# A change to a kernel

A Trainium2 kernel in Tile. Each change is traced through the code before it is run; then its result is given, and at the end why.

## The inputs

From the reference program:

~~~python
kernel_name = 'mk_gnn_resnorm_d4_gnn_r8_89de73'
~~~

The reference program's inputs, by name, type and shape:

~~~text
x: float32 [12500, 64]
src: int32 [200000]
dst: int32 [200000]
edge_type_33: int32 [200000]
edge_weight1: float32 [200000, 1]
L0_gnn_relation_emb: float32 [32, 64]
L1_gnn_msg_W: float32 [2, 64, 129]
L1_gnn_msg_b: float32 [2, 64]
L1_gnn_gru_Wih: float32 [2, 192, 64]
L1_gnn_gru_bih: float32 [2, 192]
L1_gnn_gru_Whh: float32 [2, 192, 64]
L1_gnn_gru_bhh: float32 [2, 192]
L2_gnn_W1_l: float32 [64, 16]
L2_gnn_b1: float32 [16]
L2_gnn_W1_r: float32 [64, 16]
L2_gnn_W2_l: float32 [16, 64]
L2_gnn_b2: float32 [64]
L2_gnn_W2_r: float32 [16, 64]
L3_gnn_W1_l: float32 [128, 64]
L3_gnn_b1: float32 [128]
L3_gnn_W1_r: float32 [128, 64]
L3_gnn_W2_l: float32 [64, 128]
L3_gnn_b2: float32 [64]
L3_gnn_W2_r: float32 [64, 128]
~~~

## The kernel

This version passes the check below. Parts that the changes do not touch are left out, as marked.

~~~python
from contextlib import ExitStack
import numpy as np
import concourse.bass as bass
import concourse.tile as tile
from concourse import mybir
from concourse.bass import ds
from concourse.masks import make_identity
from concourse._compat import with_exitstack
F32 = mybir.dt.float32
BF16 = mybir.dt.bfloat16
I32 = mybir.dt.int32
I16 = mybir.dt.int16
# ... lines 13 to 19 left out
P = 128
N = 12500
E = 200000
D = 64
NB = (N + P - 1) // P
# ... lines 25 to 28 left out
G = 7
# ... lines 30 to 43 left out
GN = 2 * P
NG = NB // 2
# ... lines 46 to 51 left out
HG = 7
# ... lines 53 to 62 left out
def general(ctx: ExitStack, tc: tile.TileContext, ins, out: bass.AP):
    nc = tc.nc
    vec, act, pool, pe = nc.vector, nc.scalar, nc.gpsimd, nc.tensor
    tt, ts, stt, copy = vec.tensor_tensor, vec.tensor_scalar, vec.scalar_tensor_tensor, vec.tensor_copy
    const = ctx.enter_context(tc.tile_pool(name="const", bufs=1))
    dram = ctx.enter_context(tc.tile_pool(name="dram", bufs=1, space=DRAM))
# ... lines 69 to 94 left out
    nc.sync.dma_start(out=t2_b, in_=ins["t2_b"].to_broadcast([P, D]))
# ... lines 96 to 99 left out
    with ExitStack() as st:
# ... lines 101 to 105 left out
        before = sp.tile([P, P], F32, name="before")
# ... lines 107 to 125 left out
        for key, other, meta, w, blk in (("src", "dst", meta_s, 4, blk_s), ("dst", "src", meta_d, 2, blk_d)):
# ... lines 127 to 160 left out
            tt(ge, tile_no.unsqueeze(2).to_broadcast([VP, VJ, NB]),
               end[:VP].unsqueeze(1).to_broadcast([VP, VJ, NB]), OP.is_ge)
# ... lines 163 to 167 left out
            slot = sp.tile([EP, EJ], F32, name="slot")
# ... lines 169 to 182 left out
            with tc.For_i(0, EJ, SCAT) as j:
# ... lines 184 to 188 left out
                for c in range(SCAT):
# ... lines 190 to 194 left out
                    done.append(s)
    keep = ctx.enter_context(tc.tile_pool(name="keep", bufs=1))
# ... lines 197 to 222 left out
    def gather(o, table, ix):
        pool.indirect_dma_start(out=o, out_offset=None, in_=table[:, :],
                                in_offset=bass.IndirectOffsetOnAxis(ap=ix, axis=0))
    def one_hot(o, col, width):
        n = col.shape[1]
        tt(o, iota_n[:, :width].unsqueeze(1).to_broadcast([P, n, width]),
           col.unsqueeze(2).to_broadcast([P, n, width]), OP.is_equal)
# ... lines 230 to 237 left out
    def add_to_blocks(ps, bt, v0, w):
        vals = blocks_of(bt, v0, DVE)
        for k in range(G):
            s = acc[:, ds(vals[k] * w, w)]
            i = tt(s, s, ps[:, k * w : (k + 1) * w], OP.add)
        used[DVE].append(i)
    def sum_rows(table, w, meta, mw, blk):
        vec.memset(acc[:, : NB * w], 0.0)
        with ExitStack() as st:
            wp = st.enter_context(tc.tile_pool(name="sum_w", bufs=4))
            pp = st.enter_context(tc.tile_pool(name="sum_p", bufs=4, space=PSUM))
            with tc.For_i(0, NT, TI) as i:
                used.clear()
                mt, bt, ix = load_tiles(wp, meta, mw, blk, i)
                for v0 in range(0, TI, G):
                    gt = wp.tile([P, G, w], F32, name="gt")
                    for k in range(G):
                        gather(gt[:, k, :], table, ix[:, v0 + k : v0 + k + 1])
                    oh = wp.tile([P, G, P], F32, name="oh")
                    one_hot(oh, mt[:, v0 : v0 + G, 1], P)
                    ps = pp.tile([P, G * w], F32, name="ps")
                    for k in range(G):
                        pe.matmul(ps[:, k * w : (k + 1) * w], oh[:, k, :], gt[:, k, :], start=True, stop=True)
                    add_to_blocks(ps, bt, v0, w)
    def layer_norm(cp, o, y):
# ... lines 263 to 266 left out
        tt(y, y, s.unsqueeze(2).to_broadcast([P, n, D]), OP.subtract)
# ... lines 268 to 273 left out
        tt(o, y, v.unsqueeze(2).to_broadcast([P, n, D]), OP.mult)
# ... lines 275 to 310 left out
    def edge_coefficients(cp, T, HS, RS, dots):
# ... lines 312 to 314 left out
        def both(a):
            return a.unsqueeze(1).to_broadcast([P, 2, SB])
# ... lines 317 to 464 left out
    def hyper_hop(table):
        w = D + 2
        vec.memset(acc, 0.0)
        with ExitStack() as st:
            wp = st.enter_context(tc.tile_pool(name="hop_w", bufs=2))
            cp = st.enter_context(tc.tile_pool(name="hop_c", bufs=1))
            pp = st.enter_context(tc.tile_pool(name="hop_p", bufs=1, space=PSUM))
            with tc.For_i(0, NT, TI) as i:
                used.clear()
                mt, bt, ix = load_tiles(wp, meta_s, 4, blk_s, i)
                for s0 in range(0, TI, SB):
                    T = wp.tile([P, SB, D + 2], F32, name="T")
                    HS = wp.tile([P, SB, HW], F32, name="HS")
                    RS = wp.tile([P, SB, D + 2], F32, name="RS")
# ... lines 479 to 481 left out
                    for g0 in range(0, SB, G):
                        v0, gs = s0 + g0, slice(g0, g0 + G)
                        for k in range(G):
                            gather(T[:, g0 + k, :], table, ix[:, v0 + k : v0 + k + 1])
# ... lines 486 to 505 left out
                        used[PE].append(m)
# ... lines 507 to 513 left out
                    for g0 in range(0, SB, G):
                        v0, gs = s0 + g0, slice(g0, g0 + G)
                        def wide(c):
                            return c[:, gs].unsqueeze(2).to_broadcast([P, G, D])
# ... lines 518 to 529 left out
                        ps = pp.tile([P, G * w], F32, name="ps", bufs=2)
                        for k in range(G):
                            pe.matmul(ps[:, k * w : (k + 1) * w], oh[:, g0 + k, :], msg[:, k, :],
                                      start=True, stop=True)
                        add_to_blocks(ps, bt, v0, w)
    for hop in range(2):
        hyper_hop(hyper_nodes())
        av = acc_of(D + 2)
        with tc.tile_pool(name="c1", bufs=2) as cp:
# ... lines 539 to 541 left out
            for c, cs in chunks():
                e = H[:, cs, 0:D]
                tt(e, av[:, cs, 0:D], d[:, cs].unsqueeze(2).to_broadcast([P, CH, D]), OP.mult)
# ... lines 545 to 551 left out
                tt(e, e, s.unsqueeze(2).to_broadcast([P, CH, D]), OP.mult)
# ... lines 553 to 563 left out
    for r in range(2):
# ... lines 565 to 569 left out
        with ExitStack() as st:
            wp = st.enter_context(tc.tile_pool(name="gru_w", bufs=2))
            pp = st.enter_context(tc.tile_pool(name="gru_p", bufs=1, space=PSUM))
            for b0, n in groups():
# ... lines 574 to 576 left out
                tt(u[:, :n, D:], cur[:, bs, 0:D], cur[:, bs, D + 1 : D + 2].to_broadcast([P, n, D]), OP.mult)
# ... lines 578 to 589 left out
                at = wp.tile([D + 1, GB, P], F32, name="at")
# ... lines 591 to 613 left out
    with ExitStack() as l2:
# ... lines 615 to 618 left out
        with ExitStack() as st:
            wp = st.enter_context(tc.tile_pool(name="s1_w", bufs=2))
            pp = st.enter_context(tc.tile_pool(name="s1_p", bufs=2, space=PSUM))
# ... lines 622 to 627 left out
                py = pp.tile([P, GB, 32], F32, name="py")
# ... lines 629 to 639 left out
        tt(h16, av[:, :, 0:16], dinv.unsqueeze(2).to_broadcast([P, NB, 16]), OP.mult)
# ... lines 641 to 646 left out
        tt(hc[:, :, 0:16], acc_of(16), dinv.unsqueeze(2).to_broadcast([P, NB, 16]), OP.mult)
        with ExitStack() as st:
            wp = st.enter_context(tc.tile_pool(name="s2_w", bufs=2))
            pp = st.enter_context(tc.tile_pool(name="s2_p", bufs=2, space=PSUM))
# ... lines 651 to 656 left out
                py = pp.tile([P, GB, D], F32, name="py")
# ... lines 658 to 667 left out
    with ExitStack() as st:
        wp = st.enter_context(tc.tile_pool(name="t_w", bufs=2))
        pp = st.enter_context(tc.tile_pool(name="t_p", bufs=2, space=PSUM))
        for b0, n in groups():
            bs = slice(b0, b0 + n)
            m = wp.tile([P, GB, D], F32, name="m")
            tt(m[:, :n, :], av[:, bs, :], dinv[:, bs].unsqueeze(2).to_broadcast([P, n, D]), OP.mult)
# ... lines 675 to 694 left out
            tt(H[:, bs, 0:D], pq[:, :n, D:], t2_b.unsqueeze(1).to_broadcast([P, n, D]), OP.add)
    sum_rows(table, D, meta_d, 2, blk_d)
    with tc.tile_pool(name="c3", bufs=2) as cp:
        for c, cs in chunks():
            t = cp.tile([P, CH, D], F32, name="t")
            tt(t, av[:, cs, :], dinv[:, cs].unsqueeze(2).to_broadcast([P, CH, D]), OP.mult)
# ... lines 701 to 717 left out
def fast(ctx: ExitStack, tc: tile.TileContext, ins, out: bass.AP, flag):
    nc = tc.nc
    vec, act, pool, pe = nc.vector, nc.scalar, nc.gpsimd, nc.tensor
    tt, ts, stt, copy = vec.tensor_tensor, vec.tensor_scalar, vec.scalar_tensor_tensor, vec.tensor_copy
    const = ctx.enter_context(tc.tile_pool(name="const", bufs=1))
    dram = ctx.enter_context(tc.tile_pool(name="dram", bufs=1, space=DRAM))
# ... lines 724 to 734 left out
    slc = const.tile([P, NG, NG], F16, name="slc")
# ... lines 736 to 738 left out
    d_rows = dram.tile([NG, NG, P], F16, name="d_rows")
    s_rows = dram.tile([NG, NG, P], F16, name="s_rows")
    l_code = dram.tile([EP * EJ], F32, name="l_code")
    l_pay = dram.tile([NPAY, EP * EJ], BF16, name="l_pay")
    with ExitStack() as st:
        sp = st.enter_context(tc.tile_pool(name="sort", bufs=1))
        begin = sp.tile([1, NG], I32, name="begin")
        with ExitStack() as pre:
            sw = pre.enter_context(tc.tile_pool(name="list", bufs=1))
# ... lines 748 to 762 left out
            at = sw.tile([1, NG], F32, name="at")
# ... lines 764 to 772 left out
            for f, k in ((0, "src"), (1, "dst")):
                lo = sw.tile([EP, EJ], I32, name=f"lo{f}")
                ts(lo, keys[k], GN - 1, None, OP.bitwise_and)
# ... lines 776 to 784 left out
        pp = st.enter_context(tc.tile_pool(name="bk_p", bufs=1, space=PSUM))
# ... lines 786 to 804 left out
        dlc = fixed("dlc", [P, NG, NG], F16)
# ... lines 806 to 808 left out
        for b in range(NG):
# ... lines 810 to 817 left out
            tt(og, iota_a, ga.unsqueeze(1).to_broadcast([P, GA, WC]), OP.is_equal)
# ... lines 819 to 836 left out
            while n > 1:
# ... lines 838 to 846 left out
            act.copy(rk, rank.unsqueeze(2).to_broadcast([P, WC, P]))
            lane = wp.tile([P, WC, P], BF16, name="lane")
            tt(lane, iota_l.unsqueeze(1).to_broadcast([P, WC, P]), rk, OP.is_equal)
            v = wp.tile([P, NPAY, NG, WC], BF16, name="v")
            vr = v.rearrange("p f a c -> p (f a) c")
            for f in range(NPAY):
                tt(v[:, f], og[:, 0:NG, :], pay[:, f, :].unsqueeze(1).to_broadcast([P, NG, WC]), OP.mult)
            po = pp.tile([P, 3, P], F32, name="po", bufs=2)
            for c in range(WC):
                for i, r in enumerate((0, 2 * NG, NPAY * NG - P)):
# ... lines 857 to 871 left out
            act.activation(slc[:, :, b], tr[:, 0, :], AF.Copy, bias=-1.0)
            act.activation(dlc[:, b, :], tr[:, 1, :], AF.Copy, bias=-1.0)
            act.copy(ws[:, :, k], tr[:, 2, :])
            if k == IG - 1:
                bs = slice(b + 1 - IG, b + 1)
                nc.sync.dma_start(out=wgt[:, :, bs], in_=ws)
                for i, r in enumerate((hr[:NG], hr[NG:], yr)):
                    nc.sync.dma_start(out=hop_rows[:, b // IG, i, :, :], in_=r)
                nc.sync.dma_start(out=d_rows[:, bs, :], in_=hr[NG:])
                nc.sync.dma_start(out=s_rows[bs, :, :].rearrange("b a p -> a b p"), in_=hr[:NG])
        nc.sync.dma_start(out=d_cols, in_=dlc)
# ... lines 883 to 913 left out
    def layer_norm(cp, o, y):
# ... lines 915 to 918 left out
        tt(y, y, s.unsqueeze(2).to_broadcast([P, n, D]), OP.subtract)
# ... lines 920 to 925 left out
        tt(o, y, v.unsqueeze(2).to_broadcast([P, n, D]), OP.mult)
# ... lines 927 to 931 left out
    hk = hops.enter_context(tc.tile_pool(name="hop_k", bufs=1))
    HE = slice(3, 3 + D)
    iota_r = hk.tile([P, GN, HG], F16, name="iota_r")
    pool.iota(iota_r, pattern=[[1, GN], [0, HG]], base=0, channel_multiplier=0, allow_small_or_imprecise_dtypes=True)
# ... lines 936 to 958 left out
        for at, by in ((NREL, NREL), (2 * NREL, NREL), (3 * NREL, 1000)):
# ... lines 960 to 962 left out
    def hyper_nodes(res):
        table = dram.tile([NP, TW], F32, name="tab_h", bufs=2)
        heads = dram.tile([NP, 3 * RW], BF16, name="heads", bufs=2)
        with tc.tile_pool(name="hn", bufs=2) as cp:
            H = cp.tile([P, NB, HN], F32, name="H", bufs=1)
            for c, cs in chunks():
                t = cp.tile([P, CH, D], F32, name="t")
                if res is None:
# ... lines 971 to 1004 left out
    def mean_direction(cp, o, t, cs):
        tt(o, t, dinv[:, cs].unsqueeze(2).to_broadcast([P, CH, D]), OP.mult)
# ... lines 1007 to 1013 left out
        tt(o, o, s.unsqueeze(2).to_broadcast([P, CH, D]), OP.mult)
    def in_order(todo):
        def part(a):
            return a.tensor.name, a.offset, a.offset + sum((n - 1) * s for s, n in a.ap[1:])
        def meet(xs, ys):
            return any(p[0] == q[0] and p[1] <= q[2] and q[1] <= p[2] for p in map(part, xs) for q in map(part, ys))
# ... lines 1020 to 1026 left out
        at, res = {}, []
        while len(res) < n:
# ... lines 1029 to 1032 left out
            res.append(todo[j][0:2])
        return res
    def edge_coefficients(cp, nn, hc, hd, t_tr):
# ... lines 1036 to 1038 left out
        def both(a):
            return a.unsqueeze(1).to_broadcast([P, 2, HT])
        def wait():
            todo.append([])
        def later(do, on_act=False):
            def record(out, *args, **kw):
                ins = [a for a in args if isinstance(a, bass.AP)]
                todo[-1].append((lambda: do(out, *args, **kw), on_act, [out], ins))
            return record
        tt, ts, stt = later(vec.tensor_tensor), later(vec.tensor_scalar), later(vec.scalar_tensor_tensor)
# ... lines 1049 to 1180 left out
    by_edge = dram.tile([NG * NS, P, GN, HG], BF16, name="by_edge")
    def hyper_hop(heads, extra, res, first):
        w = 3 * D + extra
        n_all = NG * NS
        with ExitStack() as st:
            wp = st.enter_context(tc.tile_pool(name="hop_w", bufs=2))
            cp = st.enter_context(tc.tile_pool(name="hop_c", bufs=1))
            pp = st.enter_context(tc.tile_pool(name="hop_p", bufs=2, space=PSUM))
            st.enter_context(tc.manual_schedule(engines={PE, DVE, mybir.EngineType.Activation, mybir.EngineType.Pool}))
            head, T, HS, RS, cols, coef, wx, mx, ps, gen, pm, oh = ({} for _ in range(12))
            def front(n):
                k, g = divmod(n, NS)
                if g == 0:
                    head[k] = wp.tile([P, 2, 3 * RW], BF16, name="hx")
                    nc.sync.dma_start(out=head[k], in_=rows(heads)[:, 2 * k : 2 * k + 2, :])
                    if extra:
                        wk = wp.tile([P, NG], F32, name="wk")
                        nc.sync.dma_start(out=wk, in_=wgt[:, k, :])
                        wx[k] = wp.tile([P, NG, 4], BF16, name="wx", bufs=4)
                        pool.tensor_copy(wx[k][:, :, 0], wk)
                        pool.tensor_tensor(wk, wk, wx[k][:, :, 0], OP.subtract)
                        pool.tensor_copy(wx[k][:, :, 1], wk)
                        pool.tensor_tensor(wx[k][:, :, 2], wk, wx[k][:, :, 1], OP.subtract)
                        pool.memset(wx[k][:, :, 3], 1.0)
                o = wp.tile([P, 5, HG, P], BF16, name="o", bufs=2 if first else 3)
                if first:
                    row = wp.tile([P, 3, HG, P], F16, name="row")
                    nc.sync.dma_start(out=row, in_=hop_rows[k : k + 1, g].rearrange(
                        "a f b p -> a (f b p)").to_broadcast([P, 3 * HG * P]))
                    ts(o[:, 0:2], row[:, 0:2], iota_p[:, 0:1], None, OP.is_equal)
                    ts(o[:, 2:4], row[:, 0:2], iota_p[:, 1:2], None, OP.is_equal)
                    ts(o[:, 4], row[:, 2], iota_f, None, OP.is_equal)
# ... lines 1213 to 1239 left out
            def dots(n):
                k, g = divmod(n, NS)
# ... lines 1242 to 1254 left out
                for i, o in enumerate((hd[:, 0, s], hd[:, 1, s], t_tr[:, s])):
                    vec.tensor_reduce(o, q[:, i], AX.X, OP.add)
                    yield
            def weigh_tails(n):
                k, g = divmod(n, NS)
                c = coef[k][1][:, g * HG : (g + 1) * HG].unsqueeze(2).to_broadcast([P, HG, D])
                tt(T[n][:, :, 3:], T[n][:, :, 3:], c, OP.mult)
                yield
            def weigh(n, rels):
                k, g = divmod(n, NS)
# ... lines 1265 to 1267 left out
            def add(n):
                pm[n] = pp.tile([P, HG, D], F32, name="pm")
                for i, x in enumerate((HS[n][:, :, 0:D], RS[n][:, :, 3:], T[n][:, :, 3:])):
# ... lines 1271 to 1279 left out
            def onehots(n):
                k, g = divmod(n, NS)
                s = slice(g * HG, (g + 1) * HG)
                if extra:
                    pool.tensor_copy(mx[n][:, :, 3 * D :], wx[k][:, s, :])
                oh[n] = wp.tile([P, GN, HG], BF16, name="oh", bufs=2 if first else 3)
                if first:
                    tt(oh[n], iota_r, slc[:, k, s].unsqueeze(1).to_broadcast([P, GN, HG]), OP.is_equal)
# ... lines 1288 to 1291 left out
            def scatter(n):
                k, g = divmod(n, NS)
                if g == 0:
                    ps[k] = pp.tile([P, 2, w], F32, name="ps", bufs=1)
                for t in range(HG):
                    for q in range(2):
                        pe.matmul(ps[k][:, q, :], oh[n][:, q * P : (q + 1) * P, t], mx[n][:, t, :],
                                  start=g + t + q == 0, stop=g * HG + t == HT - 1, skip_group_check=True)
                del mx[n], pm[n], oh[n]
            def finish(k):
                parts = wp.tile([P, 2, w], F32, name="parts", bufs=1)
                act.copy(parts, ps[k])
# ... lines 1304 to 1310 left out
                if extra:
# ... lines 1312 to 1318 left out
            def phases(k, waits, limit):
                todo, c = gen[k]
                n = 0
                while todo and n < limit:
                    if not todo[0]:
                        todo.pop(0)
# ... lines 1325 to 1331 left out
                    do, on_act = todo[0].pop(0)
                    if on_act:
                        behind.append(do)
# ... lines 1335 to 1344 left out
            for s in range(n_all + lag_m + 3):
# ... lines 1346 to 1348 left out
                def more():
                    if fr is not None:
                        next(fr, None)
# ... lines 1352 to 1355 left out
                if has(lag_w):
                    bulk.append(weigh_tails(s - lag_w))
                if has(lag_m):
                    bulk.append(onehots(s - lag_m))
                if has(lag_d):
                    bulk.append(dots(s - lag_d))
                if has(lag_m + 2) and (s - lag_m - 2) % NS == NS - 1:
                    bulk.append(finish((s - lag_m - 2) // NS))
                bulk = chain(*bulk)
                k, g = divmod(s - lag_d - NS, NS)
                if 0 <= k < NG and g < len(PLAN):
                    if g == 0:
                        gen[k] = edge_coefficients(cp, *cols[k])
                    for _ in phases(k, *PLAN[g]):
                        next(bulk, None)
                for _ in bulk:
                    pass
                more()
                if has(lag_m):
                    less(s - lag_m, 0)
                if has(lag_w):
                    weigh(s - lag_w, 0)
                if has(lag_m):
                    part(s - lag_m, 1)
                more()
                if has(lag_m):
                    less(s - lag_m, 1)
                if has(lag_w):
                    weigh(s - lag_w, 1)
                if has(lag_m):
                    part(s - lag_m, 2)
                for do in behind:
                    do()
                more()
                if has(lag_m + 1):
                    scatter(s - lag_m - 1)
                if has(lag_w):
                    add(s - lag_w)
            assert not (gen or pm or mx or HS)
    res = None
    for hop in range(2):
        table, heads = hyper_nodes(res)
        res = dram.tile([NP, D], F32, name="res", bufs=2)
        hyper_hop(heads, 0 if hop else 4, res, hop == 0)
        if hop == 0:
            ts(dinv, wc[:, :, 1], 1.0, None, OP.max)
            vec.reciprocal(dinv, dinv)
    hops.close()
    keep = ctx.enter_context(tc.tile_pool(name="keep", bufs=1))
    def weights(name, shape):
        t = keep.tile(shape, F32, name=f"w_{name}")
        nc.sync.dma_start(out=t, in_=ins[name])
        return t
    msg_e = keep.tile([P, 2, D], F32, name="msg_e")
    nc.sync.dma_start(out=msg_e, in_=ins["msg_e"].rearrange("t k f -> k t f"))
    msg_n = keep.tile([XW, 2, D], F32, name="msg_n")
    nc.sync.dma_start(out=msg_n, in_=ins["msg_n"].rearrange("t k f -> k t f"))
    gru_i = keep.tile([D + 1, 2, 3 * D], F32, name="gru_i")
    nc.sync.dma_start(out=gru_i, in_=ins["gru_i"].rearrange("t k f -> k t f"))
    gru_h = keep.tile([XW, 2, 3 * D], F32, name="gru_h")
    nc.sync.dma_start(out=gru_h, in_=ins["gru_h"].rearrange("t k f -> k t f"))
    s1_w = weights("s1", [XW, 32])
    s2_w = weights("s2", [33, D])
    t1_l = weights("t1_l", [D, P])
    t1_r = weights("t1_r", [XW, P])
    t2_w = weights("t2", [P, 2 * D])
    t2_b = keep.tile([P, D], F32, name="t2_b")
    nc.sync.dma_start(out=t2_b, in_=ins["t2_b"].to_broadcast([P, D]))
    X = keep.tile([P, NB, XW], F32, name="X")
    H = keep.tile([P, NB, XW], F32, name="H")
    hc, xr = H[:, :, 0:33], H[:, :, 33:49]
    tabs = [keep.tile([P, NB, 3 * D], BF16, name=f"xs{i}") for i in range(2)]
    at_t = [keep.tile([D + 1, 2, P], F32, name=f"at{i}") for i in range(2)]
    for t in at_t:
        vec.memset(t[D : D + 1], 1.0)
    PG = 2 * HG
    iota_r = keep.tile([P, GN, PG], F16, name="iota_r")
    pool.iota(iota_r, pattern=[[1, GN], [0, PG]], base=0, channel_multiplier=0, allow_small_or_imprecise_dtypes=True)
    dlc = keep.tile([P, NG, NG], F16, name="dlc")
    nc.sync.dma_start(out=dlc, in_=d_cols)
    with tc.tile_pool(name="c1", bufs=2) as cp:
        for c, cs in chunks():
            t = cp.tile([P, CH, D], F32, name="t")
            load_x(t, c)
            e1 = cp.tile([P, CH, D], F32, name="e1")
            nc.sync.dma_start(out=e1, in_=rows(table)[:, cs, 3:])
            r = cp.tile([P, CH, D], F32, name="r")
            nc.sync.dma_start(out=r, in_=rows(res)[:, cs, :])
            e = cp.tile([P, CH, D], F32, name="e")
            mean_direction(cp, e, r, cs)
            stt(e, e1, 0.5, e, OP.mult, OP.add)
            stt(e, t, 0.25, e, OP.mult, OP.add)
            tt(t, t, e, OP.add)
            layer_norm(cp, X[:, cs, 0:D], t)
            split(cp, tabs[0][:, cs, :], X[:, cs, 0:D], D)
    copy(X[:, :, D : D + 2], wc)
    vec.memset(X[:, :, D + 2 : XW], 1.0)
    copy(H[:, :, D:XW], X[:, :, D:XW])
# ... lines 1454 to 1526 stand in the diff
            scatter(*pend.pop(0))
    def total(o, ps, w):
        vec.tensor_reduce(o, ps[:, :, 0 : 3 * w].rearrange("p h (i d) -> p h d i", i=3), AX.X, OP.add)
        yield
    def norm(o, y):
        s = wp.tile([P, 2], F32, name="n_s")
        vec.tensor_reduce(s, y, AX.X, OP.add)
        yield
        ts(s, s, 1.0 / D, None, OP.mult)
        yield
        tt(y, y, s.unsqueeze(2).to_broadcast([P, 2, D]), OP.subtract)
        yield
        q = wp.tile([P, 2, D], F32, name="n_q")
        act.activation(q, y, AF.Square)
        yield
        v = wp.tile([P, 2], F32, name="n_v")
        vec.tensor_reduce(v, q, AX.X, OP.add)
        yield
        act.activation(v, v, AF.Sqrt, bias=eps, scale=1.0 / D)
        yield
        vec.reciprocal(v, v)
        yield
        tt(o, y, v.unsqueeze(2).to_broadcast([P, 2, D]), OP.mult)
        yield
    def parts_of(o, x, w):
        act.copy(o[:, :, 0:w], x)
        yield
        r = wp.tile([P, 2, D], F32, name="sp_r")[:, :, :w]
        tt(r, x, o[:, :, 0:w], OP.subtract)
        yield
        act.copy(o[:, :, w : 2 * w], r)
        yield
        tt(o[:, :, 2 * w : 3 * w], r, o[:, :, w : 2 * w], OP.subtract)
        yield
    def pair(k):
        return slice(2 * k, 2 * k + 2)
    def mean(o, t, k):
        tt(o, t, dinv[:, pair(k)].unsqueeze(2).to_broadcast([P, 2, t.shape[2]]), OP.mult)
    def gru_node(r):
        cur = X if r == 0 else H
        def node(k, ps):
            bs = pair(k)
            u = wp.tile([P, 2, 2 * D], F32, name="u")
            yield from total(u[:, :, 0:D], ps, D)
            tt(u[:, :, D:], cur[:, bs, 0:D], cur[:, bs, D + 1 : D + 2].to_broadcast([P, 2, D]), OP.mult)
            yield
            pu = bank("n0", 1, [P, 4, P])
            for b in range(2):
                pe.transpose(pu[:, b, :], u[:, b, :], ident)
                pe.transpose(pu[:XW, 2 + b, :], cur[:, 2 * k + b, 0:XW], ident)
            yield
            ut = wp.tile([P, 2, P], F32, name="fa")
            act.copy(ut, pu[:, 0:2, :])
            vt = wp.tile([P, 2, P], F32, name="fb")[:XW]
            act.copy(vt, pu[:XW, 2:4, :])
            yield
            pa = bank("n1", 1, [D, 2, P])
            pe.matmul(pa, msg_e[:, r, :], ut, start=True, stop=False)
            pe.matmul(pa, msg_n[:, r, :], vt, start=False, stop=True)
            yield
            at = at_t[k % 2]
            act.copy(at[:D], pa)
            yield
            pg = bank("n2", 1, [P, 2, 4 * D])
            for b in range(2):
                pe.matmul(pg[:, b, 0 : 2 * D], at[:, b, :], gru_i[:, r, 0 : 2 * D], start=True, stop=False)
                pe.matmul(pg[:, b, 0 : 2 * D], vt[:, b, :], gru_h[:, r, 0 : 2 * D], start=False, stop=True)
                pe.matmul(pg[:, b, 2 * D : 3 * D], at[:, b, :], gru_i[:, r, 2 * D :], start=True, stop=True)
                pe.matmul(pg[:, b, 3 * D :], vt[:, b, :], gru_h[:, r, 2 * D :], start=True, stop=True)
                yield
            rz = wp.tile([P, 2, 2 * D], F32, name="rz")
            act.activation(rz, pg[:, :, 0 : 2 * D], AF.Sigmoid)
            yield
            c = wp.tile([P, 2, D], F32, name="c")
            tt(c, rz[:, :, 0:D], pg[:, :, 3 * D :], OP.mult)
            yield
            tt(c, c, pg[:, :, 2 * D : 3 * D], OP.add)
            yield
            act.activation(c, c, AF.Tanh)
            yield
# ... lines 1607 to 1611 left out
            if r == 0:
                tt(H[:, bs, 0:D], y, c, OP.add)
                yield
                yield from parts_of(tabs[1][:, bs, :], H[:, bs, 0:D], D)
# ... lines 1616 to 1621 left out
            pv = bank("n0", 1, [P, 2, P])
# ... lines 1623 to 1628 left out
            py = bank("n1", 1, [P, 2, 32])
# ... lines 1630 to 1636 left out
            vec.memset(tabs[0][:, bs, 48:49], 1.0)
            yield from parts_of(tabs[0][:, bs, :], hc[:, bs, 0:16], 16)
        return node
    def first_mean(k, ps):
        bs = pair(k)
        d = dinv[:, bs]
        ts(d, ps[:, :, 48], 1.0, None, OP.max)
        yield
        vec.reciprocal(d, d)
        t = wp.tile([P, 2, 16], F32, name="m16")
        yield from total(t, ps, 16)
        mean(t, t, k)
        yield
        tt(t, t, xr[:, bs, :], OP.add)
        yield
        h16 = hc[:, bs, 16:32]
        vec.tensor_relu(h16, t)
        yield
        yield from parts_of(tabs[1][:, bs, :], h16, 16)
    def second_mean(k, ps):
        bs = pair(k)
        t = wp.tile([P, 2, 16], F32, name="m16")
        yield from total(t, ps, 16)
        mean(hc[:, bs, 0:16], t, k)
        yield
        pv = bank("n0", 1, [P, 2, P])
        for b in range(2):
            pe.transpose(pv[:33, b, :], hc[:, 2 * k + b, :], ident)
        yield
        vt = wp.tile([P, 2, P], F32, name="fb")[:33]
        act.copy(vt, pv[:33])
        yield
        py = bank("n1", 1, [P, 2, D])
        for b in range(2):
            pe.matmul(py[:, b, :], vt[:, b, :], s2_w, start=True, stop=True)
        yield
        y = wp.tile([P, 2, D], F32, name="y")
        tt(y, X[:, bs, 0:D], py, OP.add)
        yield
        yield from norm(X[:, bs, 0:D], y)
        yield from parts_of(tabs[0][:, bs, :], X[:, bs, 0:D], D)
    def third_mean(k, ps):
        bs = pair(k)
        t = wp.tile([P, 2, D], F32, name="y")
        yield from total(t, ps, D)
        mean(t, t, k)
        yield
        pu = bank("n0", 1, [P, 4, P])
        for b in range(2):
            pe.transpose(pu[:D, b, :], t[:, b, :], ident)
            pe.transpose(pu[:XW, 2 + b, :], X[:, 2 * k + b, :], ident)
        yield
        mt = wp.tile([P, 2, P], F32, name="fa")[:D]
        act.copy(mt, pu[:D, 0:2, :])
        vt = wp.tile([P, 2, P], F32, name="fb")[:XW]
        act.copy(vt, pu[:XW, 2:4, :])
        yield
        ph = bank("n1", 1, [P, 2, P])
        pe.matmul(ph, t1_l, mt, start=True, stop=False)
        pe.matmul(ph, t1_r, vt, start=False, stop=True)
        yield
        ht = wp.tile([P, 2, P], F32, name="fc")
        act.activation(ht, ph, AF.Relu)
        yield
        pq = bank("n2", 1, [P, 2, P])
        for b in range(2):
            pe.matmul(pq[:, b, :], ht[:, b, :], t2_w, start=True, stop=True)
        yield
        q = wp.tile([P, 2, D], F32, name="q")
        act.copy(q, pq[:, :, 0:D])
        tt(H[:, bs, 0:D], pq[:, :, D:], t2_b.unsqueeze(1).to_broadcast([P, 2, D]), OP.add)
        yield
        yield from parts_of(tabs[1][:, bs, :], q, D)
    def last_mean(k, ps):
        bs = pair(k)
        t = wp.tile([P, 2, D], F32, name="y")
        yield from total(t, ps, D)
        mean(t, t, k)
        yield
        tt(t, t, H[:, bs, 0:D], OP.add)
        yield
        tt(t, t, X[:, bs, 0:D], OP.add)
        yield
        o = wp.tile([P, 2, D], F32, name="o_out")
        yield from norm(o, t)
        if k < NG - 1:
            nc.sync.dma_start(out=o_rows[:, bs, :], in_=o)
# ... lines 1724 to 1736 stand in the diff
    rel = f["L0_gnn_relation_emb"]
    msg_w, msg_b = f["L1_gnn_msg_W"], f["L1_gnn_msg_b"]
    rnds = msg_w.shape[0]
    swap = lambda a: np.swapaxes(a, 1, 2)
    return {
        "x": f["x"],
        "src": f["src"].reshape(EP, EJ),
        "dst": f["dst"].reshape(EP, EJ),
        "etype": f["edge_type_33"].reshape(EP, EJ),
        "eweight": f["edge_weight1"].reshape(EP, EJ),
        "rel": np.concatenate([rel[-1:], rel]),
        "msg_e": swap(msg_w[:, :, : 2 * D]),
        "msg_n": np.concatenate([zeros(rnds, D, D), swap(msg_w[:, :, 2 * D :]), msg_b[:, None, :], zeros(rnds, 1, D)], 1),
        "gru_i": np.concatenate([swap(f["L1_gnn_gru_Wih"]), f["L1_gnn_gru_bih"][:, None, :]], 1),
        "gru_h": np.concatenate([swap(f["L1_gnn_gru_Whh"]), zeros(rnds, 2, 3 * D), f["L1_gnn_gru_bhh"][:, None, :]], 1),
        "s1": np.concatenate([
            np.concatenate([f["L2_gnn_W1_l"], f["L2_gnn_W1_r"]], 1), zeros(2, 32),
            np.concatenate([zeros(1, 16), f["L2_gnn_b1"][None]], 1)]),
        "s2": np.concatenate([f["L2_gnn_W2_l"], f["L2_gnn_W2_r"], f["L2_gnn_b2"][None]]),
        "t1_l": f["L3_gnn_W1_l"].T,
        "t1_r": np.concatenate([f["L3_gnn_W1_r"].T, zeros(2, P), f["L3_gnn_b1"][None]]),
        "t2": np.concatenate([f["L3_gnn_W2_l"].T, f["L3_gnn_W2_r"].T], 1),
        "t2_b": f["L3_gnn_b2"][None],
    }
def kernel(**inputs):
    import concourse.bacc as _bacc
    from concourse.bass_utils import run_bass_kernel_spmd as _run
    nc = _bacc.Bacc("TRN2", target_bir_lowering=False, num_devices=1)
    arrays, ins = {}, {}
    for name, a in _layout(inputs).items():
        a = np.ascontiguousarray(a)
        arrays[f"in_{name}_dram"] = a
        ins[name] = nc.dram_tensor(f"in_{name}_dram", a.shape, mybir.dt.from_np(a.dtype), kind="ExternalInput").ap()
    out = nc.dram_tensor("out_0_dram", (N, D), F32, kind="ExternalOutput").ap()
    with tile.TileContext(nc) as tc:
        tile_gnn_stack(tc, ins, out)
    r = _run(nc, [arrays], core_ids=[0])
    return r.results[0]["out_0_dram"]
~~~

## The check

Each version is built for the chip and then run in the instruction-level simulator with its race detector on. The run must end, and the outputs must be finite and agree with the reference within bounds. A version can fail by a data race, a semaphore race, a deadlock, NaN or inf, wrong values, a read of memory that it has not written, or a refusal by the build. The simulator fills memory that was never written with NaN and refuses most reads of bytes that still belong to an earlier tile. Tile gives a tile its slot at its first write; tiles of one tag take their slots in the order in which the code first writes them, while other ready work may be reordered; a deadlock over slots is found when the kernel is built.

## Change 1, to the kernel above

~~~diff
--- before.py
+++ after.py
@@ -1454,73 +1454,74 @@
     wp = ctx.enter_context(tc.tile_pool(name="pass_w", bufs=2))
     pp = ctx.enter_context(tc.tile_pool(name="pass_p", bufs=1, space=PSUM))
     ctx.enter_context(tc.manual_schedule(engines={PE, DVE, mybir.EngineType.Activation, mybir.EngineType.Pool}))
+    APART = 2
     queue = []
     def bank(name, bufs, shape):
         n = int(np.prod(shape[1:]))
         t = pp.tile([P, 512], F32, name=name, bufs=bufs)[: shape[0], :n]
         return t if len(shape) == 2 else t.rearrange("p (a b) -> p a b", a=shape[1])
-    def advance(n):
-        while queue and n > 0:
-            if next(queue[0][2], queue) is queue:
-                queue.pop(0)
-            else:
-                n -= 1
-    def sum_pass(no, xs, g_rows, s_cols, w, node, rate, extra=0):
+    clock = [0]
+    def piece(e):
+        if next(e[3], queue) is queue:
+            queue.remove(e)
+    def tick():
+        clock[0] += 1
+        for e in list(queue):
+            if (clock[0] - e[2]) % APART == 0:
+                piece(e)
+    def sum_pass(no, xs, g_rows, s_cols, w, node, extra=0):
         wx = 3 * w + extra
         nj = min(HG, 512 // wx)
-        steps = [(k, j0, min(PG, NG - j0)) for k in range(NG) for j0 in range(0, NG, PG)]
-        pend, ps = [], {}
-        def prepare(k, j0, n):
+        all_tiles = NG * NG
+        rows_flat = g_rows.rearrange("k j p -> (k j p)")
+        cols_flat = s_cols.rearrange("p k j -> p (k j)")
+        steps = [(t, min(PG, all_tiles - t)) for t in range(0, all_tiles, PG)]
+        pend, ps, ready = [], {}, []
+        def prepare(t0, n):
             row = wp.tile([P, PG, P], F16, name="row")
-            nc.sync.dma_start(out=row[:, :n, :], in_=g_rows[k : k + 1, j0 : j0 + n, :].rearrange(
-                "o g p -> o (g p)").to_broadcast([P, n * P]))
+            nc.sync.dma_start(out=row[:, :n, :], in_=rows_flat[t0 * P : (t0 + n) * P].unsqueeze(0).to_broadcast([P, n * P]))
             o = wp.tile([P, 2, PG, P], BF16, name="o")
             s = wp.tile([P, GN, PG], BF16, name="s")
             ready.append((o, s))
             for q in range(2):
                 ts(o[:, q, :n, :], row[:, :n, :], iota_p[:, q : q + 1], None, OP.is_equal)
                 yield
-            tt(s[:, :, :n], iota_r[:, :, :n], s_cols[:, k, j0 : j0 + n].unsqueeze(1).to_broadcast([P, GN, n]),
+            tt(s[:, :, :n], iota_r[:, :, :n], cols_flat[:, t0 : t0 + n].unsqueeze(1).to_broadcast([P, GN, n]),
                OP.is_equal)
             yield
-        def gather(k, js, o):
+        def gather(js, o, prep):
             pg = bank("pg", 3, [P, nj, wx])
-            for t, (j, jo) in enumerate(js):
+            for t, (k, j, jo) in enumerate(js):
+                while queue and queue[0][0] < no and queue[0][1] <= j:
+                    piece(queue[0])
                 for q in range(2):
                     pe.matmul(pg[:, t, :], o[:, q, jo, :], xs[:, 2 * j + q, 0:wx], start=q == 0, stop=q == 1)
+                if t % 2 or len(js) == 1:
+                    next(prep, None)
+                    tick()
             gb = wp.tile([P, 6 * D], BF16, name="gb", bufs=4)[:, : nj * wx].rearrange("p (a b) -> p a b", a=nj)
             act.copy(gb[:, : len(js), :], pg[:, : len(js), :])
             return gb
-        def scatter(k, js, s, gb):
-            if js[0][0] == 0:
-                ps[k] = bank("ps", 2, [P, 2, wx])
-            for t, (j, jo) in enumerate(js):
+        def scatter(js, s, gb):
+            for t, (k, j, jo) in enumerate(js):
+                if j == 0:
+                    ps[k] = bank("ps", 2, [P, 2, wx])
                 for h in range(2):
                     pe.matmul(ps[k][:, h, :], s[:, h * P : (h + 1) * P, jo], gb[:, t, :],
                               start=j + h == 0, stop=j == NG - 1, skip_group_check=True)
-                if (t + 1) * rate // len(js) > t * rate // len(js):
-                    advance((t + 1) * rate // len(js) - t * rate // len(js))
-            if js[-1][0] == NG - 1:
-                queue.append((no, k, node(k, ps.pop(k))))
-        ready = []
+                if j == NG - 1:
+                    queue.append((no, k, clock[0], node(k, ps.pop(k))))
         for _ in prepare(*steps[0]):
             pass
-        for i, (k, j0, n) in enumerate(steps):
+        for i, (t0, n) in enumerate(steps):
             o, s = ready.pop(0)
             prep = prepare(*steps[i + 1]) if i + 1 < len(steps) else iter(())
-            units = [range(t, min(t + nj, n)) for t in range(0, n, nj)]
-            for u in units:
-                js = [(j0 + t, t) for t in u]
-                while queue and queue[0][0] < no and queue[0][1] <= js[-1][0]:
-                    advance(1)
-                gb = gather(k, js, o)
-                pend.append((k, js, s, gb))
-                for _ in range(-(-3 // len(units))):
-                    next(prep, None)
-                if len(pend) > 2:
+            for u in range(0, n, nj):
+                js = [(*divmod(t0 + t, NG), t) for t in range(u, min(u + nj, n))]
+                gb = gather(js, o, prep)
+                pend.append((js, s, gb))
+                if len(pend) > (2 if nj == 2 else 1):
                     scatter(*pend.pop(0))
-                if len(queue) > 1:
-                    advance(rate)
             for _ in prep:
                 pass
         while pend:
@@ -1724,13 +1725,14 @@
         else:
             nc.sync.dma_start(out=o_rows[:, 2 * k, :], in_=o[:, 0, :])
             nc.sync.dma_start(out=out[(NB - 1) * P :, :], in_=o[:LAST, 1, :])
-    sum_pass(0, tabs[0], d_rows, slc, D, gru_node(0), 1)
-    sum_pass(1, tabs[1], d_rows, slc, D, gru_node(1), 2)
-    sum_pass(2, tabs[0], s_rows, dlc, 16, first_mean, 2, extra=1)
-    sum_pass(3, tabs[1], s_rows, dlc, 16, second_mean, 4)
-    sum_pass(4, tabs[0], s_rows, dlc, D, third_mean, 1)
-    sum_pass(5, tabs[1], s_rows, dlc, D, last_mean, 1)
-    advance(1 << 20)
+    sum_pass(0, tabs[0], d_rows, slc, D, gru_node(0))
+    sum_pass(1, tabs[1], d_rows, slc, D, gru_node(1))
+    sum_pass(2, tabs[0], s_rows, dlc, 16, first_mean, extra=1)
+    sum_pass(3, tabs[1], s_rows, dlc, 16, second_mean)
+    sum_pass(4, tabs[0], s_rows, dlc, D, third_mean)
+    sum_pass(5, tabs[1], s_rows, dlc, D, last_mean)
+    while queue:
+        piece(queue[0])
 def _layout(i):
     f = {k: np.asarray(v) for k, v in i.items()}
     zeros = lambda *s: np.zeros(s, np.float32)
~~~

### Trace

1. The diff, in its order.
- `APART = 2`, `clock`, `piece`, `tick` replace `advance`. Every queued node gets a piece on each second tick.
- `steps` becomes a flat list over `all_tiles = NG * NG`, so one step may cross rows. `row`, `o`, `s` keep their tags in `pass_w` (bufs=2). The views are `rows_flat` and `cols_flat`.
- `gather` now forces older nodes, issues `next(prep, None)` and ticks between its matmuls. Tag `pg` has 3 banks and `gb` 4 slots.
- `scatter` allocates `ps` at `j == 0` and queues the node at `j == NG - 1`.
- The pend limit is 2 when `nj == 2`, else 1.
- The calls lose `rate`, and the end drains with `piece(queue[0])`.

2. Shapes. NB = 98, NG = 49, GN = 256, PG = 2*7 = 14, all_tiles = 2401. There are 172 steps; the last has t0 = 2394 and n = 7. `rows_flat[t0*P:(t0+n)*P]` ends at 2401*128, the end of the table. `cols_flat` merges k and j of a dense [P, 49, 49] tile, so column t is (k, j) = divmod(t, 49), the same element as `s_cols[:, k, j]`. Indices hold.

3. Banks. `pg` 3, `ps` 2, `n0`, `n1`, `n2` one each: 8 banks of 2 KiB, the PSUM total. With w = D, wx = 192 and nj = 2; with w = 16, wx = 49 or 48 and nj = 7 (343 columns). One `ps` bank holds 2*192 = 384 columns. `start=j + h == 0` clears the bits of the bank once, and h = 1 then overwrites where bits are clear, as the Trainium skill's PSUM page allows on disjoint columns. This closes.

4. Do two nodes in flight collide on `n0` or `n1`? In the D passes one unit of 2 tiles gives one tick, so nodes sit 24 or 25 ticks apart and two rows make 49 ticks, an odd number. `pu` is written in piece 3 and read in piece 4. The tail's bank pieces of `gru_node(1)` lie partly behind left-out lines (1616 to 1636), so their exact overlap stays open; nothing is claimed from it.

5. Are reads of `tabs` ordered after their writes? `while queue and queue[0][0] < no and queue[0][1] <= j: piece(queue[0])` precedes the matmul that reads `xs[:, 2 * j + q]`. Nodes k <= j are thus fully emitted first, and Tile adds the waits. No stale read.

6. The slots of `s` with nj = 2. Step i has 7 units, and one `next(prep)` falls in each of units 0, 1, 2. The third writes `s(i+1)`, which takes the slot of `s(i-1)`. At the end of step i-1 pend holds its last 2 units. Unit 0 of step i scatters one and unit 1 the other. The write in unit 2 follows every reader in program order. This closes.

7. The slots of `s` with nj = 7. Step i has 2 units of 7. In unit 0, `if t % 2 or len(js) == 1` holds at t = 1, 3, 5, so all three `next(prep)` calls fall within that one gather, and `s(i+1)` is written at t = 5. The pend limit is 1: after step i-1, its unit 1 is still pending, and its scatter is issued only after unit 0's gather of step i has ended. So the DVE `tt(s...)` waits on a PE scatter that stands later in PE order. Is that alone fatal? Only if PE, before that scatter, needs a DVE instruction standing behind this `tt`. In an ordinary row the matmul at t = 6 needs only `o(i)` and `xs`, both produced earlier, so the wait resolves.

8. The first row of pass 2, where forcing acts. Step i = 3 has t0 = 42, and unit 0 is tiles 42 to 48, all in row 0. At t = 4, 5, 6, j is 46, 47, 48. At t = 5 node 47 is forced, its matmul issued, and then `next(prep)` emits the DVE write of `s(4)`, blocked on the slot of `s(2)`. The pending entry is unit 1 of step 2 (tiles 35 to 41), which reads `s(2)`.

9. Then t = 6, j = 48: is node 48 of pass 1 still unfinished? It is queued by the flush `while pend:` at the end of pass 1. Tiles 0 to 47 give 18 ticks from six full units plus 3 from t = 1, 3, 5: 21 ticks, about 10 pieces. Printed pieces of `gru_node`: `total` 1, `tt` 2, transposes 3, copies 4, `pa` 5, `at` 6, `pg` 7 and 8, `rz` 9, `c` mult 10, `c` add 11, tanh 12, and more up to the final `parts_of` into `tabs[0]`, which alone has four. It is far from done, whatever the left-out lines hold.

10. So at t = 6 the loop emits the rest of node 48: DVE ops (`tt(c, c, pg...)`, later `tt(o[:, :, 2 * w : 3 * w], ...)`), PE transposes and matmuls into `n0` and `n1` that depend on them, and then the gather matmul reading `xs[:, 96]` and `xs[:, 97]`, written by these ops. `manual_schedule(engines={PE, DVE, ...})` names both engines, so both keep code order.

11. The cycle. DVE: write of `s(4)` waits for release of `s(2)`; node 48's DVE ops stand behind it. PE: node 48's transposes and the j = 48 matmul wait for those DVE ops; the scatter of step 2's unit 1, the last reader of `s(2)`, stands behind them. Neither queue can move. Does another slot free it? `wp` has bufs=2 and `s` has no override; the other slot holds `s(3)`, whose scatters come later still. Nothing opens the cycle.

12. Remaining places. `gb`: at most 3 live of 4. `o(i+1)` reuses `o(i-1)`, whose gathers are all issued earlier. In pass 3 the same place recurs with `first_mean`, about 9 pieces, probably finished by then. The last drain runs one node at a time and looks harmless.

13. Weighing: the slot cycle of step 11 follows from printed lines on any schedule keeping engine order, and it is found when the kernel is built, before any value is compared. The bank overlaps of step 4 are only possible. The forecast is a deadlock over the slots of `s` in the first row of pass 2.

Verdict before the run: it deadlocks (chance of passing: 6 in 100).

### Result

The version deadlocked.

~~~text
DeadlockException: Deadlock detected!
Tile row_168944 (needed by I-168945, InstDMACopy from kernel.py::1482) is waiting for a slot of tag 'row' (without tag= or offset=, a tile's tag is its name) of pool 'pass_w' (bufs=2); all of that tag's slots are held by row_168797, row_168872.
Tile s_168672 (needed by I-168707, InstTensorTensor from kernel.py::1489) is waiting for a slot of tag 's' (without tag= or offset=, a tile's tag is its name) of pool 'pass_w' (bufs=2); all of that tag's slots are held by s_168495, s_168584.
If the tiles on a line above must be live at the same time, raise bufs= for their tag or give some of them another tag.
  line 1773, in kernel: with tile.TileContext(nc) as tc:
~~~

## Trying a fix

Step 11 found it. `s_168672`, wanted by I-168707, matches `s(4)`; holders `s_168495` and `s_168584` match `s(2)` and `s(3)`. `row_168944` waits only because DVE stands still. The third `next(prep, None)` must follow the pending scatter; a third 7168-byte `s` slot would cost SBUF.

~~~diff
--- before.py
+++ after.py
@@ -1498,5 +1498,6 @@
                     pe.matmul(pg[:, t, :], o[:, q, jo, :], xs[:, 2 * j + q, 0:wx], start=q == 0, stop=q == 1)
                 if t % 2 or len(js) == 1:
-                    next(prep, None)
+                    if t < 5:
+                        next(prep, None)
                     tick()
             gb = wp.tile([P, 6 * D], BF16, name="gb", bufs=4)[:, : nj * wx].rearrange("p (a b) -> p a b", a=nj)
~~~

With `nj == 7`, unit 0 now makes two calls and unit 1 makes the third at t = 1, after the scatter of the previous step's last unit. Every reader of the reused `s` slot then precedes the write, in passes 2 and 3 alike. With `nj == 2` nothing moves, and no space is added. The remaining risk is an overlap of nodes on `n0` or `n1` in left-out lines, which the first deadlock could hide; it looks unlikely. Chance of passing: 84 in 100.

The patched version passed the check.

The run confirms that moving the third prepare call to unit 1 cures the fault, with the banks and forcing unchanged; the patched version was not run on a chip. It gives up the `s` prefetch within unit 0. `sum_pass(3, ...)` shares the mended line. "must follow the pending scatter" is too strong: forcing node 48 before that call would also open the cycle. That the holders are `s(2)` and `s(3)` is inferred; the message prints no step.

## Why change 1 failed

Two rules decide the case, both from the code: `pass_w` has bufs=2, and `manual_schedule` keeps code order on PE and DVE. A write that waits for a slot is safe only if PE reaches the slot's last reader without work queued behind that write. Before the change, forcing ran ahead of each gather and prepare calls after it, so node 48 was forced ahead of the write of `s(4)`, and no forced work stood between that write and the scatter that frees its slot.

On a chip. The build stops while the instructions are being ordered, so no program exists and nothing reaches a chip.

The trace in hindsight. Steps 7 to 11 decided it and hold. The message confirms the tag, its two slots and the blocked write; it does not print the pass, so step 8's place stays likely. Step 12's doubt about pass 3 recounts as closed: `first_mean` has nine yields and ends on its tenth piece, which falls on tick 20, before the third call at t = 5.

Step 10's transposes rest partly on left-out lines, but the cycle needs only the printed `parts_of` into `tabs[0]`. Step 4's bank question was left open; the patched version keeps the same banks and `tick` and passes.

To carry over. When prefetch writes are moved inside a consumer loop, check that the write reusing a slot is emitted after the old tile's last reader. If it is not, check whether anything that must finish before that reader can run, forced or not, stands behind this write on the engine that it blocks.
